# A change to a kernel

A Trainium2 kernel in Tile for eight cores. Each change is traced through the code before it is run; then its result is given, and at the end why.

## The inputs

The reference program's inputs, by name, type and shape, before any split over the cores:

~~~text
x: bfloat16 [2708, 256]
adj: bfloat16 [2708, 2708]
L0_gnn_gat_W: bfloat16 [3, 256, 256]
L0_gnn_gat_a: bfloat16 [3, 512, 1]
L0_gnn_edge_Wih: bfloat16 [768, 256]
L0_gnn_edge_Whh: bfloat16 [768, 256]
L0_gnn_edge_bih: bfloat16 [768]
L0_gnn_edge_bhh: bfloat16 [768]
L0_gnn_node_Wih: bfloat16 [768, 256]
L0_gnn_node_Whh: bfloat16 [768, 256]
L0_gnn_node_bih: bfloat16 [768]
L0_gnn_node_bhh: bfloat16 [768]
L1_gnn_W: bfloat16 [256, 256]
L1_gnn_a_src: bfloat16 [4, 64]
L1_gnn_a_dst: bfloat16 [4, 64]
L1_gnn_bias: bfloat16 [256]
~~~

## The kernel

This version passes the check below. Parts that the changes do not touch are left out, as marked.

~~~python
import numpy as np
import ml_dtypes
import concourse.bass as bass
from concourse import mybir
F32 = mybir.dt.float32
BF = mybir.dt.bfloat16
ALU = mybir.AluOpType
AF = mybir.ActivationFunctionType
AX = mybir.AxisListType
ET = mybir.EngineType
N, H = 2708, 256
R, S, SP, P = 8, 339, 352, 115
TO = (0, 112, 224)
TW = (112, 112, 115)
GROUPS = [list(range(8))]
START = [338 * r + r // 2 for r in range(R)]
TINY = 1e-37
CSH = 40.0
DELTA = 1e-30
BIG = 1e38
PC = 264
def input_shard_spec():
    return {}
def kdim(r, t):
    return 114 if (r % 2 == 0 and t == 2) else TW[t]
def ov(ap):
    (rs, _), inner = ap.ap[0], ap.ap[1]
    return bass.AP(ap.tensor, ap.offset, [[rs, P], [112 * rs, 3], list(inner)])
E_LO, E_HI, SMAX = -30.0, 110.0, 24.0
W_, ST_ = 116, 108
def safe_path(tc, ins, out):
    nc = tc.nc
    x, adj = ins["x"], ins["adj"]
    jts = [(j * 128, min(128, N - j * 128)) for j in range((N + 127) // 128)]
    NJ = len(jts)
    er_d = nc.dram_tensor("sf_er", [6, N], F32)
    ns_d = nc.dram_tensor("sf_ns", [N, 256], BF)
    x1_d = nc.dram_tensor("sf_x1", [N, 256], F32)
    h1_d = nc.dram_tensor("sf_h1", [N, 256], BF)
    ss_d = nc.dram_tensor("sf_ss", [4, N], F32)
    sd_d = nc.dram_tensor("sf_sd", [N, 4], F32)
    bf = ml_dtypes.bfloat16
    eye_d = nc.inline_tensor(np.eye(128, dtype=np.float32).astype(bf), name="sf_eye")
    nI_d = nc.inline_tensor((1 - np.eye(128)).astype(np.float32).astype(bf), name="sf_neye")
    def load_rows(dst, src2d):
        nf = N // 128
        nc.sync.dma_start(out=dst[:, 0:nf, :], in_=src2d[0:nf * 128, :].rearrange("(j p) c -> p j c", p=128))
        nc.sync.dma_start(out=dst[0:N - nf * 128, nf, :], in_=src2d[nf * 128:N, :])
    def layer_norm(sp, v, name):
        st = sp.tile([W_, 6], F32, name=name + "st")
        mv = sp.tile([W_, 2], F32, name=name + "mv")
        nc.vector.bn_stats(out=st[:], in_=v)
        nc.vector.bn_aggr(out=mv[:], in_=st[:])
        sd = sp.tile([W_, 1], F32, name=name + "sd")
        nc.vector.tensor_scalar(out=sd[:], in0=mv[:, 1:2], scalar1=1e-5, scalar2=None, op0=ALU.add)
        nc.scalar.activation(out=sd[:], in_=sd[:], func=AF.Sqrt)
        nc.vector.reciprocal(out=sd[:], in_=sd[:])
        nc.vector.tensor_scalar(out=v, in0=v, scalar1=mv[:, 0:1], scalar2=sd[:], op0=ALU.subtract, op1=ALU.mult)
    def transp(sp, pp, src, name):
        t = sp.tile([128, 2, W_], BF, name=name)
        for fb in range(2):
            p_ = pp.tile([128, 128], BF, tag="t", bufs=2, name="p_")
            nc.tensor.transpose(p_[:, 0:W_], src[:, fb * 128:(fb + 1) * 128], idb[0:W_, 0:W_])
            nc.vector.tensor_copy(out=t[:, fb, :], in_=p_[:, 0:W_])
        return t
    with tc.sbuf_pool(name="sf0", bufs=1) as s0:
        idb = s0.tile([128, 128], BF, name="idb")
        nc.sync.dma_start(out=idb[:], in_=eye_d[:, :])
        nid = s0.tile([128, 128], BF, name="nid")
        nc.sync.dma_start(out=nid[:], in_=nI_d[:, :])
        def masked_rows(sp, i0, de=None):
            a = sp.tile([W_, N], BF, name="a")
            nc.sync.dma_start(out=a[:], in_=adj[bass.ds(i0, W_), :])
            if de is not None:
                blk = sp.tile([W_, W_], F32, name="blk")
                nc.vector.tensor_tensor(out=blk[:], in0=a[:, bass.ds(i0, W_)], in1=idb[0:W_, 0:W_], op=ALU.mult)
                nc.vector.tensor_reduce(out=de, in_=blk[:], axis=AX.X, op=ALU.add)
            nc.vector.tensor_tensor(out=a[:, bass.ds(i0, W_)], in0=a[:, bass.ds(i0, W_)], in1=nid[0:W_, 0:W_], op=ALU.mult)
            return a
        with tc.sbuf_pool(name="sf1", bufs=1) as s1:
            hW = s1.tile([128, NJ, 768], BF, name="hW")
            with tc.sbuf_pool(name="sf2", bufs=1) as s2, tc.psum_pool(name="sfp", bufs=1) as pp:
                hA = s2.tile([128, NJ, 256], BF, name="hA")
                load_rows(hA, x)
                gW = s2.tile([128, 3, 2, 256], BF, name="gW")
                nc.sync.dma_start(out=gW[:].rearrange("p k b o -> p (k b) o"), in_=ins["L0_gnn_gat_W"].rearrange("k f o -> (k f) o").rearrange("(c p) o -> p c o", p=128))
                ga = s2.tile([128, 3, 512], BF, name="ga")
                nc.gpsimd.dma_start(out=ga[:], in_=ins["L0_gnn_gat_a"].rearrange("k o u -> k (o u)").partition_broadcast(128))
                U = s2.tile([128, NJ, 12], BF, name="U")
                with tc.For_i(0, NJ, 1) as j:
                    hj = s2.tile([128, 256], BF, name="hj")
                    nc.vector.tensor_copy(out=hj[:], in_=hA[:, bass.ds(j, 1), :].rearrange("p a c -> p (a c)"))
                    hjT = s2.tile([128, 2, 128], BF, name="hjT")
                    for fb in range(2):
                        p_ = pp.tile([128, 128], BF, tag="t", bufs=2, name="p_")
                        nc.tensor.transpose(p_[:], hj[:, fb * 128:(fb + 1) * 128], idb[:])
                        nc.vector.tensor_copy(out=hjT[:, fb, :], in_=p_[:])
                    uf = s2.tile([128, 6], F32, name="uf")
                    ub = s2.tile([128, 12], BF, name="ub")
                    w3 = s2.tile([128, 768], BF, name="w3")
                    for k in range(3):
                        q = pp.tile([128, 256], F32, tag="q", bufs=2, name="q")
                        for fb in range(2):
                            nc.tensor.matmul(q[:], hjT[:, fb, :], gW[:, k, fb, :], start=(fb == 0), stop=(fb == 1))
                        nc.vector.tensor_copy(out=w3[:, k * 256:(k + 1) * 256], in_=q[:])
                        for sgn in range(2):
                            tmp = s2.tile([128, 256], F32, name="tmp")
                            nc.vector.tensor_tensor(out=tmp[:], in0=q[:], in1=ga[:, k, sgn * 256:(sgn + 1) * 256], op=ALU.mult)
                            nc.vector.tensor_reduce(out=uf[:, sgn * 3 + k:sgn * 3 + k + 1], in_=tmp[:], axis=AX.X, op=ALU.add)
                    nc.vector.tensor_copy(out=ub[:, 0:6], in_=uf[:])
                    nc.vector.tensor_tensor(out=ub[:, 6:12], in0=uf[:], in1=ub[:, 0:6], op=ALU.subtract)
                    nc.vector.tensor_copy(out=hW[:, bass.ds(j, 1), :].rearrange("p a c -> p (a c)"), in_=w3[:])
                    nc.vector.tensor_copy(out=U[:, bass.ds(j, 1), :].rearrange("p a c -> p (a c)"), in_=ub[:])
                with tc.For_i(0, N - W_ + 1, ST_) as i0:
                    a = masked_rows(s2, i0)
                    e_ps = pp.tile([W_, 24], F32, name="e_ps")
                    n_ps = pp.tile([W_, 256], F32, name="n_ps")
                    for j, (j0, w) in enumerate(jts):
                        p_ = pp.tile([128, 128], BF, tag="t", bufs=2, name="p_")
                        nc.tensor.transpose(p_[0:w, 0:W_], a[:, j0:j0 + w], idb[0:W_, 0:W_])
                        at = s2.tile([128, 3, W_], BF, tag="at", bufs=2, name="at")
                        nc.vector.tensor_copy(out=at[0:w, 0, :], in_=p_[0:w, 0:W_])
                        nc.vector.tensor_scalar(out=at[0:w, 1, :], in0=at[0:w, 0, :], scalar1=0.0, scalar2=None, op0=ALU.is_gt)
                        nc.vector.tensor_scalar(out=at[0:w, 2, :], in0=at[0:w, 0, :], scalar1=0.0, scalar2=None, op0=ALU.is_lt)
                        for g in range(2):
                            nc.tensor.matmul(e_ps[:, g * 12:(g + 1) * 12], at[0:w, 1 + g, :], U[0:w, j, :], start=(j == 0 and g == 0), stop=(j == NJ - 1), skip_group_check=True)
                        nc.tensor.matmul(n_ps[:], at[0:w, 0, :], hA[0:w, j, :], start=(j == 0), stop=(j == NJ - 1))
                    es_ = s2.tile([W_, 24], F32, name="es_")
                    nc.vector.tensor_copy(out=es_[:], in_=e_ps[:])
                    ev = es_[:].rearrange("p (g l s k) -> p g l s k", g=2, l=2, s=2)
                    sm = s2.tile([W_, 2, 2, 3], F32, name="sm")
                    nc.vector.tensor_tensor(out=sm[:], in0=ev[:, :, 0, :, :], in1=ev[:, :, 1, :, :], op=ALU.add)
                    ee = s2.tile([W_, 2, 3], F32, name="ee")
                    nc.vector.tensor_tensor(out=ee[:, 0, :], in0=sm[:, 0, 0, :], in1=sm[:, 1, 1, :], op=ALU.add)
                    nc.vector.tensor_tensor(out=ee[:, 1, :], in0=sm[:, 1, 0, :], in1=sm[:, 0, 1, :], op=ALU.add)
                    el = s2.tile([W_, 2, 3], F32, name="el")
                    nc.vector.scalar_tensor_tensor(out=el[:], in0=ee[:], scalar=0.2, in1=ee[:], op0=ALU.mult, op1=ALU.max)
                    for c in range(6):
                        nc.sync.dma_start(out=er_d[c:c + 1, bass.ds(i0, W_)].rearrange("a p -> p a"), in_=el[:].rearrange("p g k -> p (g k)")[:, c:c + 1])
                    nsb = s2.tile([W_, 256], BF, name="nsb")
                    nc.vector.tensor_copy(out=nsb[:], in_=n_ps[:])
                    nc.sync.dma_start(out=ns_d[bass.ds(i0, W_), :], in_=nsb[:])
            with tc.sbuf_pool(name="sf3", bufs=1) as s3, tc.psum_pool(name="sfq", bufs=1) as pp:
                WT = {}
                for nm in ("edge_Wih", "edge_Whh", "node_Wih", "node_Whh"):
                    wn = s3.tile([128, 6, 256], BF, tag="wn", name="wn")
                    nc.sync.dma_start(out=wn[:], in_=ins["L0_gnn_" + nm].rearrange("(b p) f -> p b f", p=128))
                    wt = s3.tile([128, 2, 768], BF, name="w_" + nm)
                    for fb in range(2):
                        for ob in range(6):
                            p_ = pp.tile([128, 128], BF, tag="t", bufs=2, name="p_")
                            nc.tensor.transpose(p_[:], wn[:, ob, fb * 128:(fb + 1) * 128], idb[:])
                            nc.vector.tensor_copy(out=wt[:, fb, ob * 128:(ob + 1) * 128], in_=p_[:])
                    WT[nm] = wt
                bias = s3.tile([128, 4, 768], BF, name="bias")
                for i, nm in enumerate(("edge_bih", "edge_bhh", "node_bih", "node_bhh")):
                    nc.gpsimd.dma_start(out=bias[:, i, :], in_=ins["L0_gnn_" + nm][:].partition_broadcast(128))
                W1 = s3.tile([128, 2, 256], BF, name="W1")
                nc.sync.dma_start(out=W1[:], in_=ins["L1_gnn_W"].rearrange("(b p) o -> p b o", p=128))
                a1 = s3.tile([128, 2, 256], BF, name="a1")
                nc.gpsimd.dma_start(out=a1[:, 0, :], in_=ins["L1_gnn_a_src"].rearrange("h c -> (h c)").partition_broadcast(128))
                nc.gpsimd.dma_start(out=a1[:, 1, :], in_=ins["L1_gnn_a_dst"].rearrange("h c -> (h c)").partition_broadcast(128))
                with tc.For_i(0, N - W_ + 1, ST_) as i0:
                    de = s3.tile([W_, 1], F32, name="de")
                    a = masked_rows(s3, i0, de[:])
                    pos = s3.tile([W_, N], BF, name="pos")
                    neg = s3.tile([W_, N], BF, name="neg")
                    nc.vector.tensor_scalar(out=pos[:], in0=a[:], scalar1=0.0, scalar2=None, op0=ALU.is_gt)
                    nc.vector.tensor_scalar(out=neg[:], in0=a[:], scalar1=0.0, scalar2=None, op0=ALU.is_lt)
                    es = s3.tile([W_, 256], F32, name="es")
                    for k in range(3):
                        v = s3.tile([W_, N], F32, name="v")
                        er = s3.tile([W_, N], F32, name="er")
                        nc.gpsimd.dma_start(out=er[:], in_=er_d[k, :].partition_broadcast(W_))
                        nc.vector.tensor_tensor(out=v[:], in0=pos[:], in1=er[:], op=ALU.mult)
                        er2 = s3.tile([W_, N], F32, name="er2")
                        nc.gpsimd.dma_start(out=er2[:], in_=er_d[3 + k, :].partition_broadcast(W_))
                        nc.vector.tensor_tensor(out=er2[:], in0=neg[:], in1=er2[:], op=ALU.mult)
                        nc.vector.tensor_tensor(out=v[:], in0=v[:], in1=er2[:], op=ALU.add)
                        nc.vector.tensor_tensor(out=er2[:], in0=pos[:], in1=neg[:], op=ALU.add)
                        nc.vector.tensor_scalar(out=er2[:], in0=er2[:], scalar1=-1.0, scalar2=9e15, op0=ALU.add, op1=ALU.mult)
                        nc.vector.tensor_tensor(out=v[:], in0=v[:], in1=er2[:], op=ALU.add)
                        mx = s3.tile([W_, 1], F32, name="mx")
                        nc.vector.tensor_reduce(out=mx[:], in_=v[:], axis=AX.X, op=ALU.max)
                        nc.vector.tensor_scalar(out=mx[:], in0=mx[:], scalar1=-1.0, scalar2=None, op0=ALU.mult)
                        den = s3.tile([W_, 1], F32, name="den")
                        nc.scalar.activation(out=v[:], in_=v[:], func=AF.Exp, bias=mx[:], accum_out=den[:])
                        pa = s3.tile([W_, N], BF, name="pa")
                        nc.vector.tensor_tensor(out=pa[:], in0=v[:], in1=a[:], op=ALU.mult)
                        o_ps = pp.tile([W_, 256], F32, name="o_ps")
                        for j, (j0, w) in enumerate(jts):
                            p_ = pp.tile([128, 128], BF, tag="t", bufs=2, name="p_")
                            nc.tensor.transpose(p_[0:w, 0:W_], pa[:, j0:j0 + w], idb[0:W_, 0:W_])
                            pT = s3.tile([128, W_], BF, tag="pT", bufs=2, name="pT")
                            nc.vector.tensor_copy(out=pT[0:w, :], in_=p_[0:w, 0:W_])
                            nc.tensor.matmul(o_ps[:], pT[0:w, :], hW[0:w, j, k * 256:(k + 1) * 256], start=(j == 0), stop=(j == NJ - 1))
                        rd = s3.tile([W_, 1], F32, name="rd")
                        nc.vector.tensor_scalar(out=rd[:], in0=den[:], scalar1=3.0, scalar2=None, op0=ALU.mult)
                        nc.vector.reciprocal(out=rd[:], in_=rd[:])
                        if k == 0:
                            nc.vector.tensor_scalar(out=es[:], in0=o_ps[:], scalar1=rd[:], scalar2=None, op0=ALU.mult)
                        else:
                            nc.vector.scalar_tensor_tensor(out=es[:], in0=o_ps[:], scalar=rd[:], in1=es[:], op0=ALU.mult, op1=ALU.add)
                    hb = s3.tile([W_, 256], BF, name="hb")
                    nc.sync.dma_start(out=hb[:], in_=x[bass.ds(i0, W_), :])
                    nsb = s3.tile([W_, 256], BF, name="nsb")
                    nc.sync.dma_start(out=nsb[:], in_=ns_d[bass.ds(i0, W_), :])
                    esb = s3.tile([W_, 256], BF, name="esb")
                    nc.vector.tensor_copy(out=esb[:], in_=es[:])
                    hT = transp(s3, pp, hb, "hT")
                    y = s3.tile([W_, 256], F32, name="y")
                    nc.vector.tensor_copy(out=y[:], in_=hb[:])
                    for g, (src, gn) in enumerate(((nsb, "edge"), (esb, "node"))):
                        xT = transp(s3, pp, src, "xT")
                        gi = s3.tile([W_, 768], F32, name="gi")
                        gh = s3.tile([W_, 768], F32, name="gh")
                        for lT, wt, dst, bi in ((xT, WT[gn + "_Wih"], gi, 2 * g), (hT, WT[gn + "_Whh"], gh, 2 * g + 1)):
                            for c in range(3):
                                q = pp.tile([W_, 256], F32, tag="q", bufs=2, name="q")
# ... lines 220 to 222 left out
                        rz = s3.tile([W_, 512], F32, name="rz")
# ... lines 224 to 226 left out
                        n = s3.tile([W_, 256], F32, name="n")
# ... lines 228 to 230 left out
                        dlt = s3.tile([W_, 256], F32, name="dlt")
# ... lines 232 to 237 left out
                    yb = s3.tile([W_, 256], BF, name="yb")
                    nc.vector.tensor_copy(out=yb[:], in_=y[:])
                    yT = transp(s3, pp, yb, "yT")
                    q = pp.tile([W_, 256], F32, tag="q", bufs=2, name="q")
                    for fb in range(2):
                        nc.tensor.matmul(q[:], yT[:, fb, :], W1[:, fb, :], start=(fb == 0), stop=(fb == 1))
                    h1 = s3.tile([W_, 256], BF, name="h1")
                    nc.vector.tensor_copy(out=h1[:], in_=q[:])
                    nc.sync.dma_start(out=h1_d[bass.ds(i0, W_), :], in_=h1[:])
                    sv = s3.tile([W_, 2, 4], F32, name="sv")
                    for g in range(2):
                        tmp = s3.tile([W_, 4, 64], F32, name="tmp")
# ... lines 250 to 254 left out
        with tc.sbuf_pool(name="sf4", bufs=1) as s4, tc.psum_pool(name="sfr", bufs=1) as pp:
            h1 = s4.tile([128, NJ, 256], BF, name="h1")
            load_rows(h1, h1_d)
            srep = s4.tile([W_, 4, N], F32, name="srep")
            nc.gpsimd.dma_start(out=srep[:], in_=ss_d[:, :].partition_broadcast(W_))
            bs = s4.tile([W_, 256], BF, name="bs")
            nc.gpsimd.dma_start(out=bs[:], in_=ins["L1_gnn_bias"][:].partition_broadcast(W_))
            with tc.For_i(0, N - W_ + 1, ST_) as j0:
                ac = s4.tile([128, NJ, W_], BF, name="ac")
                load_rows(ac, adj[:, bass.ds(j0, W_)])
                mk = s4.tile([W_, N], BF, name="mk")
                for i, (i0, w) in enumerate(jts):
                    p_ = pp.tile([128, 128], BF, tag="t", bufs=2, name="p_")
                    nc.tensor.transpose(p_[0:W_, 0:w], ac[0:w, i, :], idb[0:w, 0:w])
                    nc.vector.tensor_scalar(out=mk[:, i0:i0 + w], in0=p_[0:W_, 0:w], scalar1=0.5, scalar2=None, op0=ALU.is_gt)
                dv = s4.tile([W_, 4], F32, name="dv")
                nc.sync.dma_start(out=dv[:], in_=sd_d[bass.ds(j0, W_), :])
                y = s4.tile([W_, 256], F32, name="y")
                nc.sync.dma_start(out=y[:], in_=x1_d[bass.ds(j0, W_), :])
                nc.vector.tensor_tensor(out=y[:], in0=y[:], in1=bs[:], op=ALU.add)
                for hd in range(4):
                    v = s4.tile([W_, N], F32, name="v")
# ... lines 277 to 279 left out
                    pn = s4.tile([W_, N], F32, name="pn")
                    nc.vector.tensor_scalar(out=pn[:], in0=mk[:], scalar1=-1.0, scalar2=1e9, op0=ALU.add, op1=ALU.mult)
                    nc.vector.tensor_tensor(out=v[:], in0=v[:], in1=pn[:], op=ALU.add)
                    mx = s4.tile([W_, 1], F32, name="mx")
                    nc.vector.tensor_reduce(out=mx[:], in_=v[:], axis=AX.X, op=ALU.max)
                    nc.vector.tensor_scalar(out=mx[:], in0=mx[:], scalar1=-1.0, scalar2=None, op0=ALU.mult)
                    den = s4.tile([W_, 1], F32, name="den")
                    nc.scalar.activation(out=v[:], in_=v[:], func=AF.Exp, bias=mx[:], accum_out=den[:])
                    pb = s4.tile([W_, N], BF, name="pb")
                    nc.vector.tensor_copy(out=pb[:], in_=v[:])
                    o_ps = pp.tile([W_, 64], F32, name="o_ps")
                    for i, (i0, w) in enumerate(jts):
                        p_ = pp.tile([128, 128], BF, tag="t", bufs=2, name="p_")
                        nc.tensor.transpose(p_[0:w, 0:W_], pb[:, i0:i0 + w], idb[0:W_, 0:W_])
                        pT = s4.tile([128, W_], BF, tag="pT", bufs=2, name="pT")
# ... lines 295 to 299 left out
                ob = s4.tile([W_, 256], BF, name="ob")
                nc.vector.tensor_copy(out=ob[:], in_=y[:])
                nc.sync.dma_start(out=out[bass.ds(j0, W_), :], in_=ob[:])
def kernel(tc, ins, outs):
# ... lines 304 to 317 left out
    def manual(*more):
        return tc.manual_schedule(engines={ET.PE, ET.DVE, ET.Activation} | set(more))
    ms = manual()
    with tc.sbuf_pool(name="sb", bufs=1) as sb:
        ident = sb.tile([128, 128], BF, name="ident")
        nc.sync.dma_start(out=ident[:], in_=eye_d[:, :])
        h_own = sb.tile([P, 3, H], BF, name="h_own")
        nc.sync.dma_start(out=h_own[:], in_=ov(x[bass.ds(start, S), :]))
        own = sb.tile([128, 8], F32, name="own")
        nc.gpsimd.dma_start(out=own[:], in_=own_d[bass.ds(pid, 1), :, :].rearrange("a p r -> (a p) r"))
        ga = sb.tile([128, 3, H], BF, name="ga")
        nc.gpsimd.dma_start(out=ga[:], in_=ins["L0_gnn_gat_a"].rearrange("k o u -> k (o u)")[:, 0:256].partition_broadcast(128))
        A = sb.tile([P, 3, R, S], BF, name="A", tag="A")
        hA = sb.tile([P, R, 3, H], BF, name="hA", tag="hA")
        gW = sb.tile([128, 3, 2, H], BF, name="gW")
        def load_A(r):
            nc.sync.dma_start(out=A[:, :, r, :], in_=ov(adj[bass.ds(start, S), START[r]:START[r] + S]))
        def load_h(r):
            nc.sync.dma_start(out=hA[:, r, :, :], in_=ov(x[START[r]:START[r] + S, :]))
        def load_gW():
            nc.sync.dma_start(out=gW[:].rearrange("p k b o -> p (k b) o"), in_=ins["L0_gnn_gat_W"].rearrange("k f o -> (k f) o").rearrange("(c p) o -> p c o", p=128))
# ... lines 339 to 341 left out
        Aown = sb.tile([P, 3, P], BF, name="Aown")
        for t in range(3):
            nc.gpsimd.dma_start(out=Aown[:, t, :], in_=adj[bass.ds(start + TO[t], P), bass.ds(start + TO[t], P)])
        Wn = {nm: sb.tile([128, 6, H], BF, name="n_" + nm, tag="n_" + nm) for nm in ("edge_Whh", "edge_Wih", "node_Whh", "node_Wih")}
        bcol = sb.tile([128, 4, 6], BF, name="bcol")
        for i, nm in enumerate(("edge_bih", "edge_bhh", "node_bih", "node_bhh")):
            nc.gpsimd.dma_start(out=bcol[:, i, :], in_=ins["L0_gnn_" + nm].rearrange("(b p) -> p b", p=128))
        W1 = sb.tile([128, 2, 256], BF, name="W1")
        nc.gpsimd.dma_start(out=W1[:], in_=ins["L1_gnn_W"].rearrange("(b p) o -> p b o", p=128))
        a1 = sb.tile([128, 2, 256], BF, name="a1")
        nc.gpsimd.dma_start(out=a1[:, 0, :], in_=ins["L1_gnn_a_src"].rearrange("h c -> (h c)").partition_broadcast(128))
        nc.gpsimd.dma_start(out=a1[:, 1, :], in_=ins["L1_gnn_a_dst"].rearrange("h c -> (h c)").partition_broadcast(128))
        sel = sb.tile([P + 1, 128], BF, name="sel")
        nc.gpsimd.dma_start(out=sel[:], in_=sel_d[:, :])
        b1 = sb.tile([128, 256], BF, name="b1")
        nc.gpsimd.dma_start(out=b1[:], in_=ins["L1_gnn_bias"][:].partition_broadcast(128))
        ones = sb.tile([128, 128], BF, name="ones")
        AT = sb.tile([P, R, 3, SP], BF, name="AT", tag="AT")
        PT = sb.tile([P, R, 3, SP], BF, name="PT", tag="PT")
        nc.gpsimd.memset(ones[:], 1.0)
        with tc.psum_pool(name="ps", bufs=2) as ps, ms:
            hT = sb.tile([128, 2, S + 1], BF, name="hT")
            Dm = sb.tile([P, R, P], BF, name="Dm")
            csh = sb.tile([128, 1], F32, name="csh")
            wz = sb.tile([128, 512], BF, name="wz")
            nc.vector.memset(wz[:], 1.0)
            def warm(n, tag="misc", bufs=1, cols=512):
                w_ps = ps.tile([128, 512], F32, tag=tag, bufs=bufs, name="w_ps")
                for _ in range(n):
                    nc.tensor.matmul(w_ps[:, 0:cols], wz[:, 0:128], wz[:, 0:cols], start=True, stop=True)
            warm(8)
            tp = ps.tile([128, 2, 512], BF, tag="tp")
# ... lines 374 to 383 left out
            def at_pe(r):
                tpa = ps.tile([P, 3, 340], BF, tag="tp", name="tpa")
                for tj in range(3):
                    for t in range(3):
                        nc.tensor.transpose(tpa[:, tj, TO[t]:TO[t] + TW[t]], A[0:TW[t], t, r, TO[tj]:TO[tj] + P], ident[0:TW[t], 0:TW[t]])
                if r in (3, 6):
                    nc.vector.tensor_copy(out=AT[:, r, :, 0:S], in_=tpa[:, :, 0:S])
                else:
                    nc.scalar.copy(out=AT[:, r, :, 0:S], in_=tpa[:, :, 0:S])
            def at_diag(r):
                v = AT[:, r, :, :]
                blk = bass.AP(v.tensor, v.offset, [list(v.ap[0]), [SP + 112, 3], [1, P]])
                nc.vector.tensor_tensor(out=blk, in0=blk, in1=Dm[:, r, :].unsqueeze(1).to_broadcast([P, 3, P]), op=ALU.mult)
            def at_mask(r):
                nc.vector.tensor_scalar(out=PT[:, r, :, 0:340], in0=AT[:, r, :, 0:340], scalar1=0.0, scalar2=None, op0=ALU.is_gt)
            ns_ps = [ps.tile([128, S], F32, tag="acc", name="ns_ps") for _ in range(2)]
            def ns_mm(r):
                for fb in range(2):
                    for tj in range(3):
                        K = kdim(r, tj)
                        nc.tensor.matmul(ns_ps[fb][:], hA[0:K, r, tj, fb * 128:(fb + 1) * 128], AT[0:K, r, tj, 0:S],
                                         start=(r == 0 and tj == 0), stop=(r == R - 1 and tj == 2))
            wa = sb.tile([128, 2, 3], F32, name="wa")
            wap = sb.tile([128, 256], F32, name="wap")
            wab = sb.tile([128, 2, 6], BF, name="wab")
            U = sb.tile([P, R, 18], BF, name="U")
            usend = sb.tile([P, 3, 6], BF, name="usend")
            ulo = sb.tile([P, 3, 3], F32, name="ulo")
            uf = sb.tile([P, 3, 3], F32, name="uf")
            dd = sb.tile([P, 3, P], BF, name="dd")
            deH = sb.tile([128, S + 1], BF, name="deH")
# ... lines 415 to 436 left out
            u_ps = ps.tile([P, 3, 6], F32, tag="misc", bufs=1)
# ... lines 438 to 452 left out
            ns_mm(2)
            with tc.collective(replica_groups=GROUPS, shared_outs=[U[:]], sems=1) as cc:
                (recv,) = cc.sems
                inc = cc.remote_dma_broadcast_einops(U[:], usend[:].rearrange("p t c -> p (t c)"), remote_sem=recv, repeat="R p f -> S p R f")
# ... lines 457 to 467 left out
            deB_ps = ps.tile([128, S], F32, tag="misc", bufs=1)
# ... lines 469 to 471 left out
            Wc = sb.tile([128, 2, 268], BF, name="Wc")
            cm_ps = ps.tile([128, 256], F32, tag="misc", bufs=1, name="cm_ps")
            avg = sb.tile([128, 128], BF, name="avg")
# ... lines 475 to 479 left out
            e_ps = ps.tile([128, 3, 6], F32, tag="gr", bufs=3)
            first = True
            for r in range(R):
                for tj in range(3):
                    K = kdim(r, tj)
# ... lines 485 to 490 left out
            elo = sb.tile([P, 3, 3], F32, name="elo")
            nc.vector.tensor_copy(out=elo[:], in_=e_ps[0:P, :, 3:6])
            ef = sb.tile([P, 3, 3], F32, name="ef")
            nc.vector.tensor_tensor(out=ef[:], in0=e_ps[0:P, :, 0:3], in1=elo[:], op=ALU.add)
            esend = sb.tile([P, 9], F32, name="esend")
            nc.vector.scalar_tensor_tensor(out=esend[:].rearrange("p (t c) -> p t c", t=3), in0=ef[:], scalar=0.2, in1=ef[:], op0=ALU.mult, op1=ALU.max)
            E = sb.tile([P, R, 9], F32, name="E")
            with tc.collective(replica_groups=GROUPS, shared_outs=[E[:]], sems=1) as cc:
                (recv,) = cc.sems
                inc = cc.remote_dma_broadcast_einops(E[:], esend[:], remote_sem=recv, repeat="R p f -> S p R f")
                cc.wait_inc(recv, inc, acquire=[E[:]])
            pf = sb.tile([P, R, 9], F32, name="pf")
            nc.scalar.activation(out=pf[:], in_=E[:], func=AF.Exp, bias=csh[0:P, :])
            pb = sb.tile([P, R, 9], BF, name="pb")
            nc.vector.tensor_copy(out=pb[:], in_=pf[:])
            hps_ = {}
            def mk_hp(k, r0, r1, eng=nc.vector):
                if k not in hps_:
                    hps_[k] = sb.tile([P, R, 3, 256], BF, tag=("hpA", "hpB", "hpA")[k], name="hp%d" % k)
                for r in range(r0, r1):
                    for tj in range(3):
                        eng.tensor_scalar(out=hps_[k][:, r, tj, :], in0=hA[:, r, tj, :], scalar1=pf[:, r, tj * 3 + k:tj * 3 + k + 1], scalar2=None, op0=ALU.mult)
            mk_hp(0, 6, R, nc.gpsimd)
            mk_hp(0, 0, 2)
            good = sb.tile([P, 41], F32, name="good")
            gtmp = sb.tile([P, 2, 24], F32, name="gtmp")
            mn = sb.tile([P, R], F32, name="mn")
# ... lines 518 to 520 left out
            nsT = sb.tile([128, 2, S + 1], BF, name="nsT")
            nc.scalar.copy(out=nsT[:, 0, 0:S], in_=ns_ps[0][:])
            nc.vector.tensor_copy(out=nsT[:, 1, 0:S], in_=ns_ps[1][:])
            bh = sb.tile([128, 2, 4], F32, name="bh")
            bnh = sb.tile([128, 2, 2], F32, name="bnh")
            bni = sb.tile([128, 2, 2], F32, name="bni")
# ... lines 527 to 531 left out
            WT = {}
            def mk_wt(nm, eng, tag="gr", nb=3):
                wt = sb.tile([128, 2, 768], BF, name="t_" + nm, tag="t_" + nm)
                for fb in range(2):
                    tpw = ps.tile([128, 768], BF, tag=tag, bufs=nb, name="tpw")
                    for ob in range(6):
                        nc.tensor.transpose(tpw[:, ob * 128:(ob + 1) * 128], Wn[nm][:, ob, fb * 128:(fb + 1) * 128], ident[:])
                    if eng[fb]:
                        nc.vector.tensor_copy(out=wt[:, fb, :], in_=tpw[:])
                    else:
                        nc.scalar.copy(out=wt[:, fb, :], in_=tpw[:])
                WT[nm] = wt
            def hn_half(g):
                nm = ("edge_Whh", "node_Whh")[g]
                hnh = sb.tile([128, 2, S + 1], BF, name="hnh%d" % g)
                for fb in range(2):
                    a = ps.tile([128, S], F32, tag="tp", name="a")
                    for kb in range(2):
                        nc.tensor.matmul(a[:], WT[nm][:, kb, 512 + fb * 128:512 + (fb + 1) * 128], hT[:, kb, 0:S], start=(kb == 0), stop=(kb == 1))
                    nc.scalar.activation(out=hnh[:, fb, 0:S], in_=a[:], func=AF.Identity, scale=0.5, bias=bnh[:, g, fb:fb + 1])
                return hnh
            class Gru:
                def __init__(self, g, hnh, base2, out, pre_tags, inn_tag):
                    self.g, self.hnh, self.base2, self.out = g, hnh, base2, out
                    self.Wi, self.Wh = WT[("edge_Wih", "node_Wih")[g]], WT[("edge_Whh", "node_Whh")[g]]
                    self.th = sb.tile([128, 4, S + 1], BF, tag="th", name="th")
                    self.pt, self.it = pre_tags, inn_tag
                    self.blk, self.inn_ps, self.n, self.al, self.be = {}, {}, {}, {}, {}
                def pre(self, ob):
                    tag, nb = self.pt[ob]
                    a = ps.tile([128, S], F32, tag=tag, bufs=nb, name="a")
                    for kb in range(2):
                        nc.tensor.matmul(a[:], self.Wh[:, kb, ob * 128:(ob + 1) * 128], hT[:, kb, 0:S], start=(kb == 0), stop=False)
                    self.blk[ob] = a
                def fin(self, ob, xT):
                    a = self.blk[ob]
                    for kb in range(2):
                        nc.tensor.matmul(a[:], self.Wi[:, kb, ob * 128:(ob + 1) * 128], xT[kb], start=False, stop=(kb == 1))
                    nc.scalar.activation(out=self.th[:, ob, 0:S], in_=a[:], func=AF.Tanh, scale=0.5, bias=bh[:, self.g, ob:ob + 1])
                def inn(self, fb, xT):
                    a = ps.tile([128, S], F32, tag=self.it, name="inn")
                    nc.tensor.matmul(a[:], ident[:], self.hnh[:, fb, 0:S], start=True, stop=False)
                    for kb in range(2):
                        nc.tensor.matmul(a[:], self.Wi[:, kb, 512 + fb * 128:512 + (fb + 1) * 128], xT[kb], start=False, stop=False)
                    self.inn_ps[fb] = a
                def tt(self, fb):
                    q = sb.tile([128, S + 1], BF, tag="q", bufs=2, name="q")
                    nc.vector.tensor_tensor(out=q[:, 0:S], in0=self.th[:, fb, 0:S], in1=self.hnh[:, fb, 0:S], op=ALU.mult)
                    self.n[fb] = q
                def tn(self, fb):
                    nc.tensor.matmul(self.inn_ps[fb][:], ident[:], self.n[fb][:, 0:S], start=False, stop=True)
                    n = sb.tile([128, S + 1], BF, tag="n", bufs=2, name="n")
                    nc.scalar.activation(out=n[:, 0:S], in_=self.inn_ps[fb][:], func=AF.Tanh, bias=bni[:, self.g, fb:fb + 1])
                    self.n[fb] = n
                def zparts(self, fb):
                    z = self.th[:, 2 + fb, 0:S]
                    b_ = sb.tile([128, S + 1], BF, tag="be", bufs=2, name="be")
                    nc.vector.tensor_tensor(out=b_[:, 0:S], in0=z, in1=deH[:, 0:S], op=ALU.mult)
                    a_ = sb.tile([128, S + 1], BF, tag="al", bufs=2, name="al")
                    nc.vector.tensor_tensor(out=a_[:, 0:S], in0=z, in1=gg[:, fb, 0:S], op=ALU.mult)
                    nc.vector.tensor_tensor(out=b_[:, 0:S], in0=deH[:, 0:S], in1=b_[:, 0:S], op=ALU.subtract)
                    nc.vector.tensor_tensor(out=a_[:, 0:S], in0=a_[:, 0:S], in1=self.base2[:, fb, 0:S], op=ALU.add)
                    self.al[fb], self.be[fb] = a_, b_
                def nparts(self, fb):
                    m = sb.tile([128, S + 1], BF, tag="m", bufs=2, name="m")
                    nc.vector.tensor_tensor(out=m[:, 0:S], in0=self.n[fb][:, 0:S], in1=self.be[fb][:, 0:S], op=ALU.mult)
                    self.n[fb] = m
                def zz(self, fb):
                    z = self.th[:, 2 + fb, 0:S]
                    b_ = sb.tile([128, S + 1], BF, tag="be", bufs=2, name="be")
                    nc.vector.tensor_tensor(out=b_[:, 0:S], in0=z, in1=deH[:, 0:S], op=ALU.mult)
                    a_ = sb.tile([128, S + 1], BF, tag="al", bufs=2, name="al")
                    nc.vector.tensor_tensor(out=a_[:, 0:S], in0=z, in1=gg[:, fb, 0:S], op=ALU.mult)
                    nc.vector.tensor_tensor(out=b_[:, 0:S], in0=deH[:, 0:S], in1=b_[:, 0:S], op=ALU.subtract)
                    nc.vector.tensor_tensor(out=a_[:, 0:S], in0=a_[:, 0:S], in1=self.base2[:, fb, 0:S], op=ALU.add)
                    self.al[fb], self.be[fb] = a_, b_
                def yy(self, fb):
                    m = sb.tile([128, S + 1], BF, tag="m", bufs=2, name="m")
                    nc.vector.tensor_tensor(out=m[:, 0:S], in0=self.n[fb][:, 0:S], in1=self.be[fb][:, 0:S], op=ALU.mult)
                    nc.vector.tensor_tensor(out=self.out[:, fb, 0:S], in0=m[:, 0:S], in1=self.al[fb][:, 0:S], op=ALU.add)
            dg = sb.tile([P, 3, 3, P], BF, name="dg", tag="OUTX")
            rB = sb.tile([128, 3, S + 1], F32, name="rB")
            def mk_dg(k):
                nc.vector.tensor_tensor(out=dg[:, k, :, :], in0=ident[0:P, 0:P].unsqueeze(1).to_broadcast([P, 3, P]),
                                        in1=rden[:, :, k:k + 1].to_broadcast([P, 3, P]), op=ALU.mult)
            def mk_rB(k):
                a = ps.tile([128, S], F32, tag="gr", bufs=3, name="a")
                for t in range(3):
                    nc.tensor.matmul(a[:, TO[t]:TO[t] + TW[t]], ones[0:TW[t], :], dg[0:TW[t], k, t, 0:TW[t]], start=True, stop=True, skip_group_check=True)
                nc.scalar.copy(out=rB[:, k, 0:S], in_=a[:])
            ZT = {}
            def z_mm(k, fb, r0=0, r1=R):
                if r0 == 0:
                    ZT[k, fb] = ps.tile([128, S], F32, tag="acc", name="z_ps")
                for r in range(r0, r1):
                    for tj in range(3):
                        K = kdim(r, tj)
                        nc.tensor.matmul(ZT[k, fb][:], hps_[k][0:K, r, tj, fb * 128:(fb + 1) * 128], AT[0:K, r, tj, 0:S],
                                         start=(r == 0 and tj == 0), stop=(r == R - 1 and tj == 2))
            def z_ev(k, fb):
                z = sb.tile([128, S + 1], BF, tag="ZT", bufs=4, name="ZT")
                nc.vector.tensor_tensor(out=z[:, 0:S], in0=ZT[k, fb][:], in1=rB[:, k, 0:S], op=ALU.mult)
                ZT[k, fb] = z
            es_ps = []
            def es_mm(k, fb):
                if not es_ps:
                    es_ps.extend(ps.tile([128, S], F32, tag="gr", bufs=3, name="es_ps") for _ in range(2))
                for ob in range(2):
                    nc.tensor.matmul(es_ps[ob][:], gW[:, k, fb, ob * 128:(ob + 1) * 128], ZT[k, fb][:, 0:S],
                                     start=(k == 0 and fb == 0), stop=(k == 2 and fb == 1))
            mk_wt("edge_Whh", (0, 1))
            mk_wt("edge_Wih", (0, 1))
            gg = sb.tile([128, 2, S + 1], BF, name="gg")
            nc.vector.tensor_tensor(out=gg[:, :, 0:S], in0=hT[:, :, 0:S], in1=deH[:, 0:S].unsqueeze(1).to_broadcast([128, 2, S]), op=ALU.mult)
            hg = sb.tile([128, 2, S + 1], BF, name="hg")
            nc.vector.scalar_tensor_tensor(out=hg[:, :, 0:S], in0=gg[:, :, 0:S], scalar=2.0, in1=hT[:, :, 0:S], op0=ALU.mult, op1=ALU.add)
            hnh0 = hn_half(0)
            base2 = sb.tile([128, 2, S + 1], BF, name="base2")
# ... lines 650 to 660 left out
            Ac = sb.tile([P, R, 3, SP], BF, name="Ac", tag="A")
# ... lines 662 to 672 left out
            den_ps = ps.tile([128, 3, 3], F32, tag="misc", bufs=1)
            first = True
            for r in range(R):
                for tj in range(3):
                    K = kdim(r, tj)
# ... lines 678 to 687 left out
            ws = sb.tile([128, 2, 8], F32, name="ws")
            rden = sb.tile([P, 3, 3], F32, name="rden")
# ... lines 690 to 717 left out
            junk = sb.tile([P, 3, SP], BF, name="junk")
# ... lines 719 to 730 left out
            nm_ = sb.tile([P + 1, R, 3, SP], BF, name="nm_", tag="hpB")
            nc.vector.memset(Ac[:, :, :, S:SP], 0.0)
            def masks(r0, r1):
                for r in range(r0, r1):
                    nc.vector.tensor_scalar(out=nm_[0:P, r, :, 0:340], in0=Ac[:, r, :, 0:340], scalar1=0.5, scalar2=-BIG, op0=ALU.is_le, op1=ALU.mult)
                    nc.vector.tensor_scalar(out=Ac[:, r, :, 0:340], in0=Ac[:, r, :, 0:340], scalar1=0.5, scalar2=None, op0=ALU.is_gt)
# ... lines 737 to 748 left out
            esT = sb.tile([128, 2, S + 1], BF, name="esT")
# ... lines 750 to 763 left out
            def y_part(src, fb, first=False, last=False):
                if first:
                    hps.extend(ps.tile([P, 268], F32, tag="gr", bufs=3, name="hps") for _ in range(3))
                    yns.extend(ps.tile([P, 256], F32, tag=("tp", "tp", "misc")[t], bufs=(2, 2, 1)[t], name="yn%d" % t) for t in range(3))
                for t in range(3):
                    w = src[:, TO[t]:TO[t] + P]
                    nc.tensor.matmul(yns[t][:, fb * 128:(fb + 1) * 128], w, ident[:], start=first, stop=last, skip_group_check=True)
                    nc.tensor.matmul(hps[t][:], w, Wc[:, fb, :], start=first, stop=last)
# ... lines 772 to 779 left out
            mhalf = sb.tile([P, 1], F32, name="mhalf")
            nc.gpsimd.memset(mhalf[:], -0.5)
            class LnStats:
                def __init__(self, srcs):
                    self.srcs = srcs
                    self.sts = [sb.tile([P, 6], F32, tag="st", bufs=3, name="st") for _ in srcs]
                    self.mvs = [sb.tile([P, 2], F32, tag="mv", bufs=3, name="mv") for _ in srcs]
                    self.rss = [sb.tile([P, 1], F32, tag="rs", bufs=3, name="rs") for _ in srcs]
                    self.ves = [sb.tile([P, 1], F32, tag="ve", bufs=3, name="ve") for _ in srcs]
                def stage(self, i, k):
                    if k == 0:
                        nc.vector.bn_stats(out=self.sts[i][:], in_=self.srcs[i])
                    elif k == 1:
                        nc.vector.bn_aggr(out=self.mvs[i][:], in_=self.sts[i][:])
                    else:
                        nc.vector.tensor_scalar(out=self.ves[i][:], in0=self.mvs[i][:, 1:2], scalar1=1e-5, scalar2=None, op0=ALU.add)
                        nc.gpsimd.tensor_tensor(out=self.rss[i][:], in0=self.ves[i][:], in1=mhalf[:], op=ALU.pow)
# ... lines 797 to 800 left out
            ynS = sb.tile([P, 3, 256], F32, name="ynS")
# ... lines 802 to 804 left out
            csend = sb.tile([128, 5], F32, name="csend")
            flag = sb.tile([1, 1], mybir.dt.int32, name="flag")
            nc.gpsimd.memset(csend[:], 0.0)
            pay = [sb.tile([P, 4, 66], BF, name="pay%d" % t) for t in range(3)]
            HP = [sb.tile([P, R, PC], BF, name="HP%d" % t, tag=("n_edge_Wih", "n_edge_Whh", "n_node_Wih")[t]) for t in range(3)]
            ind = sb.tile([P, 2, 2], BF, name="ind")
# ... lines 811 to 814 left out
            CS = sb.tile([128, R, 5], F32, name="CS")
            cst = sb.tile([128, 2], F32, name="cst")
            cst2 = sb.tile([128, 2], F32, name="cst2")
            mrep = sb.tile([128, 2, 128], BF, name="mrep")
            b4b = sb.tile([P, 3, 2], BF, name="b4b")
            b4x = sb.tile([P, 3, 2], F32, name="b4x")
            b4 = sb.tile([P, 3, 2], F32, name="b4")
            x1b = sb.tile([P, 3, 256], BF, name="x1b")
            dgb = sb.tile([P, 3, 4, P], BF, name="dgb", tag="hpA")
            Bt_ps = [ps.tile([128, S], F32, tag=("acc", "acc", "misc", "gr")[hd], bufs=(2, 2, 1, 3)[hd], name="Bt_ps") for hd in range(4)]
            with tc.collective(replica_groups=GROUPS, shared_outs=[h_[:] for h_ in HP], sems=3) as cc:
# ... lines 826 to 846 left out
                Bn = sb.tile([P, 2, 340], BF, name="Bn")
                Bt = sb.tile([P, 2, 340], BF, name="Bt")
# ... lines 849 to 857 left out
            xb = sb.tile([P, 3, 256], F32, name="xb")
        NW = 4
        wd = [sb.tile([P, 2, SP], BF, name="wd%d" % i) for i in range(NW)]
        wx = [sb.tile([P, 2, SP], BF, name="wx%d" % i) for i in range(NW)]
# ... lines 862 to 864 left out
        W1z = sb.tile([128, 2, 260], BF, name="W1z")
# ... lines 866 to 868 left out
        with tc.psum_pool(name="ps2", bufs=1, reuse_waits="tile") as ps2, manual(ET.Pool):
            o_ps = [ps2.tile([128, 392], F32, name="o%d" % t) for t in range(3)]
            ks = [(r, tj) for tj in range(3) for r in range(R)]
            Q = [sb.tile([P, R // 2, 3, 2, 340], BF, name="Q%d" % i, tag=("AT", "PT")[i]) for i in range(2)]
            NB = 2
            xq = {}
            def qv(idx):
                r, tj = ks[idx]
                return Q[r // 4][:, r % 4, tj, :, 0:S]
            def mk_q(idx, nh, eng):
                r, tj = ks[idx]
                eng.tensor_tensor(out=qv(idx)[:, 0:nh, :], in0=nm_[0:P, r, tj, 0:S].unsqueeze(1).to_broadcast([P, nh, S]), in1=Bn[:, 0:nh, 0:S], op=ALU.add)
            def build_x(idx):
                r, tj = ks[idx]
                xp = ps2.tile([128, S], F32, tag="xp", bufs=3, name="xp")
                nc.tensor.matmul(xp[:], sel[:], nm_[:, r, tj, 0:S], start=True, stop=True)
                xq[idx] = xp
            def d_max(idx):
                r, tj = ks[idx]
                hpv = HP[tj][:, r, :].rearrange("p (h c) -> p h c", h=4)
                for hd in range(2):
                    nc.vector.tensor_scalar(out=wd[idx % NW][:, hd, 0:340], in0=Bt[:, hd, :], scalar1=hpv[:, 2 + hd, 65:66], scalar2=None, op0=ALU.max)
            for idx in range(NB, len(ks)):
                if idx not in (3,):
                    mk_q(idx, 1, nc.gpsimd)
                if idx == 5:
                    gv = sb.tile([P, 24], F32, name="gv")
                    nc.gpsimd.tensor_copy(out=gv[:, 0:6], in_=b4b[:].rearrange("p t h -> p (t h)"))
                    nc.gpsimd.tensor_copy(out=gv[:, 6:12], in_=b4x[:].rearrange("p t h -> p (t h)"))
                    for t in range(3):
                        nc.gpsimd.tensor_copy(out=gv[:, 12 + t * 4:16 + t * 4], in_=pay[t][:, :, 65])
                    nc.gpsimd.tensor_scalar(out=gtmp[:, 0, :], in0=gv[:], scalar1=float(np.exp(-SMAX)), scalar2=None, op0=ALU.is_ge)
                    nc.gpsimd.tensor_scalar(out=gtmp[:, 1, :], in0=gv[:], scalar1=float(np.exp(SMAX)), scalar2=None, op0=ALU.is_le)
                    nc.gpsimd.tensor_tensor(out=good[:, 17:41], in0=gtmp[:, 0, :], in1=gtmp[:, 1, :], op=ALU.mult)
                if idx in (6, 7, 8):
                    mv, rs = mvs[idx - 6]
                    nc.gpsimd.tensor_scalar(out=x1b[:, idx - 6, :], in0=ynS[:, idx - 6, :], scalar1=mv[:, 0:1], scalar2=rs[:], op0=ALU.subtract, op1=ALU.mult)
            for t in range(3):
                nc.gpsimd.tensor_tensor(out=xb[:, t, :], in0=x1b[:, t, :], in1=b1[0:P, :], op=ALU.add)
            mk_q(0, 2, nc.vector)
            d_max(0)
            mk_q(1, 2, nc.vector)
            mk_q(3, 1, nc.vector)
            for idx, (r, tj) in enumerate(ks):
                K = kdim(r, tj)
                d, xw = wd[idx % NW], wx[idx % NW]
                hpv = HP[tj][:, r, :].rearrange("p (h c) -> p h c", h=4)
                if idx + 1 < len(ks):
                    d_max(idx + 1)
                for hd in (0, 1):
                    if hd == 1 and idx >= NB:
                        nc.scalar.activation(out=xw[:, hd, 0:S], in_=xq[idx][0:P, :], func=AF.Relu, bias=hpv[:, hd, 65:66])
                    else:
                        nc.scalar.activation(out=xw[:, hd, 0:S], in_=qv(idx)[:, hd, :], func=AF.Relu, bias=hpv[:, hd, 65:66])
                nc.vector.tensor_tensor(out=d[:, :, 0:340], in0=d[:, :, 0:340], in1=Ac[:, r, tj, 0:340].unsqueeze(1).to_broadcast([P, 2, 340]), op=ALU.mult)
                if NB <= idx + 2 < len(ks):
                    build_x(idx + 2)
                for t in range(3):
                    c = slice(TO[t], TO[t] + 128)
                    nc.tensor.matmul(o_ps[t][:, 260:391], Ac[0:K, r, tj, c], HP[tj][0:K, r, 0:131], start=(idx == 0), stop=False, skip_group_check=True)
                if idx == 11:
                    cs_ps = ps2.tile([128, 2, 2], F32, name="cs_ps")
                    for fb in range(2):
                        for t in range(3):
                            nc.tensor.matmul(cs_ps[:, fb, :], x1b[0:TW[t], t, fb * 128:(fb + 1) * 128], ind[0:TW[t], t // 2, :], start=(fb == 0 and t == 0), stop=(t == 2), skip_group_check=True)
                if idx == 12:
                    with tc.collective(replica_groups=GROUPS, shared_outs=[CS[:]], sems=1) as cc:
                        nc.vector.tensor_copy(out=csend[:, 0:4], in_=cs_ps[:].rearrange("p b u -> p (b u)"))
                        nc.vector.tensor_reduce(out=csend[0:P, 4:5], in_=good[:], axis=AX.X, op=ALU.add)
                        inc = cc.remote_dma_broadcast_einops(CS[:], csend[:], remote_sem=cc.sems[0], repeat="R p f -> S p R f")
                        cc.wait_inc(cc.sems[0], inc, acquire=[CS[:]])
                if idx == 17:
                    nc.vector.tensor_reduce(out=cst[:], in_=CS[:, :, 0:4].rearrange("p r (b u) -> p b r u", b=2)[:, :, :, 0], axis=AX.X, op=ALU.add)
                    nc.vector.tensor_reduce(out=cst2[:], in_=CS[:, :, 0:4].rearrange("p (q o) (b u) -> p b q o u", b=2, o=2)[:, :, :, 1, 1], axis=AX.X, op=ALU.add)
                if idx == 16:
                    gs = sb.tile([128, 1], F32, name="gs")
                    nc.vector.tensor_reduce(out=gs[:], in_=CS[:, :, 4], axis=AX.X, op=ALU.add)
                if idx == 17:
                    gsb = sb.tile([128, 1], BF, name="gsb")
                    nc.vector.tensor_scalar(out=gsb[:], in0=gs[:], scalar1=-1.0, scalar2=41.0 * R, op0=ALU.mult, op1=ALU.add)
                    fl_ps = ps2.tile([128, 1], F32, name="fl_ps")
                    nc.tensor.matmul(fl_ps[:], ones[0:P, :], gsb[0:P, :], start=True, stop=True)
                if idx == 19:
                    nc.vector.tensor_scalar(out=flag[:], in0=fl_ps[0:1, :], scalar1=0.5, scalar2=None, op0=ALU.is_gt)
                if idx == 18:
                    nc.vector.tensor_tensor(out=cst[:], in0=cst[:], in1=cst2[:], op=ALU.add)
                    nc.vector.tensor_copy(out=b4[:], in_=b4b[:])
                if idx == 19:
                    nc.vector.tensor_scalar(out=cst[:], in0=cst[:], scalar1=DELTA / N, scalar2=None, op0=ALU.mult)
                if idx == 20:
                    nc.vector.tensor_copy(out=mrep[:], in_=cst[:].unsqueeze(2).to_broadcast([128, 2, 128]))
                if idx == 21:
                    for t in range(3):
                        for fb in range(2):
                            nc.tensor.matmul(o_ps[t][:, 0:260], mrep[:, fb, :], W1z[:, fb, :], start=False, stop=False, skip_group_check=True)
                last = idx == len(ks) - 1
                for t in range(3):
                    c = slice(TO[t], TO[t] + 128)
                    for hd in range(2):
                        nc.tensor.matmul(o_ps[t][:, 130 + hd * 65:195 + hd * 65], d[0:K, hd, c], hpv[0:K, 2 + hd, 0:65], start=False, stop=last, skip_group_check=True)
                    for hd in range(2):
                        nc.tensor.matmul(o_ps[t][:, hd * 65:hd * 65 + 65], xw[0:K, hd, c], hpv[0:K, hd, 0:65], start=False, stop=last, skip_group_check=True)
            x2 = [sb.tile([P, 256], BF, name="x2_%d" % t) for t in range(3)]
            OUT = [sb.tile([P, R, 256], BF, name="OUT%d" % t, tag=("t_edge_Wih", "t_edge_Whh", "t_node_Wih")[t]) for t in range(3)]
            y2 = sb.tile([P, 3, 256], F32, name="y2")
            os_ = sb.tile([P, 3, 4, 65], F32, name="os_")
            with tc.collective(replica_groups=GROUPS, shared_outs=[o_[:] for o_ in OUT], sems=3) as cc:
                for t in range(3):
                    for hd in range(2):
                        nc.scalar.mul(out=os_[:, t, hd, :], in_=o_ps[t][0:P, 260 + hd * 66:325 + hd * 66], mul=b4[:, t, hd:hd + 1])
                    nc.scalar.copy(out=os_[:, t, 2:4, :], in_=o_ps[t][0:P, 130:260].rearrange("p (h c) -> p h c", h=2))
                rds = [sb.tile([P, 4], F32, tag="rd", bufs=3, name="rd") for _ in range(3)]
                lnt = LnStats([y2[:, t, :] for t in range(3)])
                incs = []
                def fin2(t, k):
                    yv = y2[:, t, :].rearrange("p (h c) -> p h c", h=4)
                    if k == 0:
                        nc.vector.tensor_tensor(out=os_[:, t, 0:2, :], in0=os_[:, t, 0:2, :], in1=o_ps[t][0:P, 0:130].rearrange("p (h c) -> p h c", h=2), op=ALU.add)
                    elif k == 1:
                        nc.vector.tensor_scalar(out=rds[t][:].unsqueeze(2), in0=os_[:, t, :, 64:65], scalar1=DELTA, scalar2=None, op0=ALU.add)
                    elif k == 2:
                        nc.vector.reciprocal(out=rds[t][:], in_=rds[t][:])
                    elif k == 3:
                        nc.vector.tensor_tensor(out=yv, in0=os_[:, t, :, 0:64], in1=rds[t][:].unsqueeze(2).to_broadcast([P, 4, 64]), op=ALU.mult)
                    elif k == 4:
                        nc.vector.tensor_tensor(out=y2[:, t, :], in0=y2[:, t, :], in1=xb[:, t, :], op=ALU.add)
                    elif k < 8:
                        lnt.stage(t, k - 5)
                    else:
                        mv, rs = lnt.mvs[t], lnt.rss[t]
                        nc.vector.tensor_scalar(out=x2[t][:], in0=y2[:, t, :], scalar1=mv[:, 0:1], scalar2=rs[:], op0=ALU.subtract, op1=ALU.mult)
                        incs.append(cc.remote_dma_broadcast_einops(OUT[t][:], x2[t][:], remote_sem=cc.sems[t], repeat="R p f -> S p R f"))
                for tk in "00 01 10 02 11 03 12 04 13 05 20 06 21 07 14 22 08 15 23 16 24 17 25 18 26 27 28".split():
                    fin2(int(tk[0]), int(tk[1]))
                for t in range(3):
                    cc.wait_inc(cc.sems[t], incs[t], acquire=[OUT[t][:]])
            for t in range(3):
                for b in range(2):
                    K = kdim(b, t)
                    o0 = START[b] + TO[t]
                    dst = out[o0:o0 + K, :]
                    dst = bass.AP(dst.tensor, dst.offset, [[256, K], [677 * 256, 4], [1, 256]])
                    nc.sync.dma_start(out=dst, in_=OUT[t][0:K, :, :].rearrange("p (q b) f -> p q b f", b=2)[:, :, b, :])
        fv = nc.values_load(flag[0:1, 0:1], min_val=0, max_val=1)
    with tc.If(fv > 0):
        safe_path(tc, ins, out)
~~~

## The check

Each version is built for the chip and then run in the instruction-level simulator with its race detector on. The run must end, and the outputs must be finite and agree with the reference within bounds. A version can fail by a data race, a semaphore race, a deadlock, NaN or inf, wrong values, a read of memory that it has not written, or a refusal by the build. The simulator fills memory that was never written with NaN and refuses most reads of bytes that still belong to an earlier tile. Tile gives a tile its slot at its first write; tiles of one tag take their slots in the order in which the code first writes them, while other ready work may be reordered; a deadlock over slots is found when the kernel is built.

## Change 1, to the kernel above

~~~diff
--- before.py
+++ after.py
@@ -1010,5 +1010,5 @@
                     dst = bass.AP(dst.tensor, dst.offset, [[256, K], [677 * 256, 4], [1, 256]])
                     nc.sync.dma_start(out=dst, in_=OUT[t][0:K, :, :].rearrange("p (q b) f -> p q b f", b=2)[:, :, b, :])
         fv = nc.values_load(flag[0:1, 0:1], min_val=0, max_val=1)
-    with tc.If(fv > 0):
+    with tc.If(fv < 1):
         safe_path(tc, ins, out)
~~~

### Trace

1. There is one hunk. `with tc.If(fv > 0):` becomes `with tc.If(fv < 1):`. It alters which value of `fv` enters `safe_path(tc, ins, out)`. No shape, tag, semaphore or PSUM bank changes in the emitted body; SBUF bytes, DRAM scratch and `out` are touched only if the branch is taken.

2. What is `fv`? `flag` is the result of `is_gt` on `fl_ps` against 0.5, and `values_load` bounds it to 0..1. `gsb` is 41*8 = 328 minus the sum of good marks, so all marks good gives 0, a matmul total of 0 and flag 0. The old test skips the fallback then; the new one takes it. Ordinary data for which the fast path is meant gives 0, so `safe_path` now runs after the fast path and rewrites `out`. If flag were 1, the fast result would remain. Some lines computing `good` are left out.

3. Does the second write of `out` race with the first? The fast path stores with `nc.sync.dma_start(out=dst, ...)`, and the fallback stores `out[bass.ds(j0, W_), :]`. The Trainium skill says two DMAs on one queue are not ordered by that queue and need the completion semaphore. Here Tile tracks accesses to the same DRAM tensor and emits the waits, and many loop barriers lie between. That closes it.

4. Do the fallback's windows cover the rows? `For_i(0, 2708 - 116 + 1, 108)` gives i0 = 0, 108, ..., 2592, 25 trips. The last window ends at 2592 + 116 = 2708. Neighbouring windows overlap by 8 rows and store the same values, with the loop's back-edge barrier between trips. Coverage and bounds hold.

5. Are all bytes read by the fallback written? `load_rows(hA, x)` has nf = 2708 // 128 = 21. The first DMA fills `dst[:, 0:21, :]`. The second fills `dst[0:20, 21, :]`, because 2708 - 2688 = 20. NJ is 22. Thus `hA[20:128, 21, :]`, 108 partitions of 512 bytes, receives no write; no memset of `hA` is printed and its lines are complete.

6. Who reads those bytes? The loop `tc.For_i(0, NJ, 1)` executes `nc.vector.tensor_copy(out=hj[:], in_=hA[:, bass.ds(j, 1), :]...)` on all 128 partitions. At j = 0 all rows were loaded. At j = 10 likewise. At j = 21 partitions 20..127 are read unwritten. The later reads use `hA[0:w, j, :]` with w = 20 and are sound, but this copy has no such limit.

7. What lies there? Pool `sb` has closed, so its space may be reused. If packed from the bottom, `idb` and `nid` take 512 bytes, `hW` 22*768*2 = 33792, and block 21 of `hA` starts at 512 + 33792 + 21*512 = 45056. The earlier pool held far more than that per partition, so those bytes would be an old tile's, or NaN on partitions it did not write. The check refuses a read of the former.

8. Would the garbage reach the output if the read were allowed? `hj` is transposed, and row m of `q` depends only on column m of `hjT`; `w3`, `uf` and `ub` are row-wise. Consumers take `hW[0:w, j, ...]` and `U[0:w, j, :]`. The bad rows would stay in rows 20..127 provided that transpose mode only moves data. The values would therefore probably be right, but the read itself comes earlier.

9. Other partial tiles: `ac` is read as `ac[0:w, i, :]`, with `mk` filled over all 2708 columns. `at` and `pT` are read on `[0:w]`. `e_ps` starts once for j = 0, g = 0; the g = 1 columns find their bits clear and overwrite, as the skill's PSUM page describes. These are clean. The rest of the GRU and layer-norm lines are left out and decide nothing here.

10. Weighing: the new condition makes formerly dormant code run for flag 0. Its arithmetic appears equivalent to the fast path, which leaves a real chance of passing if the unused rows are tolerated. The first fault met is the full-height copy of block 21, certain on every schedule once the branch is entered. The forecast is a refused read of unwritten or stale bytes, ahead of NaN on the way.

Verdict before the run: it reads memory that it has not written, or goes out of bounds (chance of passing: 40 in 100).

### Result

The version read memory that it had not written, or went out of bounds.

~~~text
concourse.bass_interp.WorkerFailure: Worker process crashed during simulation: 1 (exit code 1), 2 (exit code 1), 3 (exit code 1), 4 (exit code 1), 5 (exit code 1), 6 (exit code 1), 7 (exit code 1), 8 (exit code 1)
Worker 1 raised RuntimeError: Attempt to read data for sbuf tensor hA_2014 (id: 177) accessed memory that's potentially conflicting with
- n_node_Whh_140 (line 345, id: 16)
(The other workers' errors are in this exception's `raised`, and on stderr.)
~~~

## Trying a fix

Steps 5 to 7 found it: the message's `hA_2014` is the tile with unwritten rows in block 21, and `n_node_Whh_140` (line 345) is the earlier owner. The repair must write those rows before the full-height `hj` copy; `h1` and `ac` appear limited to `[0:w]`.

~~~diff
--- before.py
+++ after.py
@@ -82,4 +82,5 @@
             with tc.sbuf_pool(name="sf2", bufs=1) as s2, tc.psum_pool(name="sfp", bufs=1) as pp:
                 hA = s2.tile([128, NJ, 256], BF, name="hA")
+                nc.vector.memset(hA[:, NJ - 1, :], 0.0)
                 load_rows(hA, x)
                 gW = s2.tile([128, 3, 2, 256], BF, name="gW")
~~~

The memset writes block 21 on all 128 partitions, and the load then overwrites rows 0 to 19, with Tile ordering the two writes. The copy to `hj` then reads only bytes of `hA`, and zeros stay in rows that no consumer uses. No space is added. The remaining risk is a second fault later in the fallback, in left-out lines or in its agreement with the reference; a pass is the likelier outcome. Chance of passing: 75 in 100.

The patched version passed the check.

The check passed, so the fallback ran to its end with `hA` fully written and its output agreed with the reference; it was not run on a chip. The patch removes the read that the check refused. By the printed code, and given step 8's proviso, it changes no value that a consumer of `hW` or `U` reads. The forecast's "rows that no consumer uses" is false: `hj` copies them; only what they become in `hW` and `U` stays unread. That `h1` is limited to `[0:w]` was a guess at left-out lines.

## Why change 1 failed

The rule is the check's own: most reads of bytes that still belong to an earlier tile are refused, whether or not the values matter, and the copy to `hj` is such a read. Given step 8's proviso, the stale rows end in rows 20 to 127 of block 21 of `hW` and `U`, which the matmuls read only as `[0:w, j, ...]`. By the printed code a chip should give the same results; not run. Before the change `fv > 0` kept the branch shut on this data.

On a chip. Only the checker objects to this; by the code and the pages no harm to the result on a chip follows (not run).

The trace in hindsight. The forecast was right, by the right cause. Steps 5 and 6 decided it. Step 7's "those bytes would be an old tile's, or NaN" is settled as the former; its address 45056 was a guess at packing, and the message confirms only that an `sb` tile lay there. Step 2 leaned on left-out lines of `good`; the result settles that the branch was entered. Step 10's "a real chance of passing" if the rows are tolerated is closed: they are not. The patched version's pass bears out its other half, that the fallback's arithmetic agrees with the reference.

To carry over. When a changed condition opens a branch that did not run before, check its code as new: for each tile that is written only in part, look for a later read that reaches past the written bytes, such as a copy of all 128 partitions of a last block with fewer rows.
